# A change to a kernel

A Trainium2 kernel in raw Bass. Each change is traced through the code before it is run; then its result is given, and at the end why.

## The inputs

From the reference program:

~~~python
kernel_name = 'mk_xattn_ffn_d1_seqx_r4_7d4b97'
~~~

The reference program's inputs, by name, type and shape:

~~~text
x: float32 [4, 1024, 256]
ctx_1024: float32 [4, 77, 256]
mask_BxS2_bk0: bool [4, 77]
L0_xattn_Wq: float32 [256, 256]
L0_xattn_bq: float32 [256]
L0_xattn_Wk: float32 [256, 256]
L0_xattn_bk: float32 [256]
L0_xattn_Wv: float32 [256, 256]
L0_xattn_bv: float32 [256]
L0_xattn_Wo: float32 [256, 256]
L0_xattn_bo: float32 [256]
L0_ffn_Wr: float32 [256, 8]
L0_ffn_W1: float32 [8, 256, 1024]
L0_ffn_W2: float32 [8, 1024, 256]
~~~

## The kernel

This version passes the check below. Parts that the changes do not touch are left out, as marked.

~~~python
from contextlib import ExitStack
import numpy as np
import concourse.bass as bass
from concourse import mybir
from concourse.alu_op_type import AluOpType as ALU
F32 = mybir.dt.float32
BF16 = mybir.dt.bfloat16
I32 = mybir.dt.int32
U8 = mybir.dt.uint8
ACT = mybir.ActivationFunctionType
AX = mybir.AxisListType
P = 128
B, S, D = 4, 1024, 256
H = 16
DH = D // H
SK = 77
E, FF = 8, 1024
TOK = B * S
CAP = int(1.25 * TOK / E)
KD = D // P
HH = H // KD
TPG = 4
GT = TPG * P
NG = TOK // GT
GPB = S // GT
FC = FF // P
SC = CAP // P
MIN_TILES = 2
ROW = D + 4
MEAN, RSTD, GATE, TOKEN = D, D + 1, D + 2, D + 3
EPS = 1e-5
MASKED = -3.0e38
FAR = 65536.0
QUARTER = 32
HALF = 64
ROUNDS = 4
PIECES = 3
def wait(eng, sem, value):
    if value <= 0:
        return
    eng.wait_ge(sem, value)
def pipeline(step):
    def at(g):
        return g if 0 <= g < NG else None
    for g in range(-2, NG + 2):
        step(at(g + 2), at(g + 1), at(g), at(g - 1), at(g - 2))
def has(g):
    return g is not None
def next_expert(n):
    return n + 1 if n + 1 < E else None
def skipped_too(c, tiles):
    return 1 if c < tiles - 1 else SC - tiles + 1
def xattn_moe(nc, x, ctxT, mask, wqT, bq, wkT, bk, wvT, bv, woT, bo, wr, w1, w2, out):
    ctx = ExitStack()
    with ctx:
        def sb(name, shape, dt=F32):
            return ctx.enter_context(nc.sbuf_tensor(name, shape, dt))
        def sem(name):
            return ctx.enter_context(nc.semaphore(name))
        slots_dram = nc.dram_tensor("slot_rows", (E * CAP, ROW), F32, kind="Internal").ap()
        ident = sb("ident", [P, P])
        ident16 = sb("ident16", [P, P], BF16)
        before = sb("before", [P, P], BF16)
        ones = sb("ones", [P, P], BF16)
# ... lines 65 to 76 left out
        wr_sb = sb("wr_sb", [P, KD, E])
# ... lines 78 to 99 left out
        sums = sb("sums", [HALF, P])
        rsum = sb("rsum", [HALF, P])
        rows = [sb(f"rows{i}", [P, TPG, ROW]) for i in range(2)]
        t_sb = sb("t_sb", [P, TPG, D])
        tT = sb("tT", [P, KD, GT])
# ... lines 105 to 111 left out
        lgT = sb("lgT", [E, GT])
# ... lines 113 to 117 left out
        onehot = sb("onehot", [P, TPG, E], BF16)
        taken = sb("taken", [P, E], BF16)
        group_taken = sb("group_taken", [P, E])
        posm = sb("posm", [P, TPG, E])
# ... lines 122 to 131 left out
        attnU = shared[:, 2 * 4 * GT:].rearrange("p (r n) -> p r n", r=ROUNDS)
# ... lines 133 to 139 left out
        attnC = [attn_mem[:, i, :, :] for i in range(2)]
        recip = attn_mem[:, 2, :, :]
# ... lines 142 to 149 left out
        tps = ctx.enter_context(nc.psum_tensor("tps", [P, 4, 512], F32))
        nat = ctx.enter_context(nc.psum_tensor("nat", [P, 2, 512], F32))
        wk = [ctx.enter_context(nc.psum_tensor(f"wk{i}", [P, 512], F32)) for i in range(2)]
# ... lines 153 to 156 left out
        wq_loaded = sem("wq_loaded")
        w_attn_loaded = sem("w_attn_loaded")
        x_loaded = [sem(f"x_loaded{g}") for g in range(NG)]
        moved = [sem(f"moved{r}") for r in range(ROUNDS)]
        recip_spread = sem("recip_spread")
        slots_zeroed = sem("slots_zeroed")
        rows_free = sem("rows_free")
# ... lines 164 to 173 left out
        mask_ready = sem("mask_ready")
# ... lines 175 to 188 left out
        q_ready = sem("q_ready")
# ... lines 190 to 198 left out
        attnU_ready = sem("attnU_ready")
        rsum_ready = sem("rsum_ready")
        attn_ready = sem("attn_ready")
        proj_ps = sem("proj_ps")
        x1_ready = sem("x1_ready")
# ... lines 204 to 208 left out
        tT_ready = sem("tT_ready")
        lgT_ps = sem("lgT_ps")
        lgT_ready = sem("lgT_ready")
# ... lines 212 to 218 left out
        posm_ready = sem("posm_ready")
# ... lines 220 to 240 left out
        WQ_LOADS = 2
        ATTN_W_LOADS = 6
        K_LOADS = 3
        V_LOADS = 2
        MASK_LOADS = 1 + B
        MOVES = 16 * 5
        SPREADS = 16 * KD * TPG
        def group(g, j=0, n=TPG):
            return slice(TPG * g + j, TPG * g + j + n)
        def used_tiles(eng, n):
            return eng.value_load(tiles_used[0:1, n:n + 1], min_val=MIN_TILES, max_val=SC)
# ... lines 252 to 258 left out
        def _(sp):
            def load_x(g):
                sp.dma_start(x_sb[:, group(g), :], x_tiles[:, group(g), :]).then_inc(x_loaded[g], 16)
            sp.sem_inc(base_stored, 16)
            load_x(0)
            sp.dma_start(wq_sb[:, :, :], wqT.rearrange("(k p) n -> p k n", p=P)).then_inc(wq_loaded, 16)
            sp.dma_start(bq_sb[:, :], bq[:, :]).then_inc(wq_loaded, 16)
            load_x(1)
            for m in range(KD):
                for par in range(2):
                    sp.dma_start(wo_sb[par * HALF:(par + 1) * HALF, m, :], wo_parts[m, par]).then_inc(w_attn_loaded, 16)
            sp.dma_start(bo_sb[:, :], bo.rearrange("(a n) -> a n", a=1).broadcast_to([P, D])).then_inc(w_attn_loaded, 16)
            sp.dma_start(wr_sb[:, :, :], wr.rearrange("(k p) e -> p k e", p=P)).then_inc(w_attn_loaded, 16)
            for g in range(2, NG):
                load_x(g)
            sp.wait_ge(consts_set, 1)
            sp.dma_start(slots_dram.rearrange("(p s) r -> p s r", p=P),
                         zeros[:, None, :].broadcast_to([P, E * CAP // P, ROW])).then_inc(slots_zeroed, 16)
            def load_weights(n):
                sp.dma_start(w1_sb[n % 2][:, :, :], w1[n].rearrange("(k p) f -> p k f", p=P)).then_inc(w_loaded[n % 2], 16)
                sp.dma_start(w2_sb[n % 2][:, :, :], w2[n].rearrange("(c p) d -> p c d", p=P)).then_inc(w_loaded[n % 2], 16)
            def move(g, r):
                m, par = r // 2, r % 2
                wait(sp, attnU_ready, ROUNDS * g + r + 1)
                at = m * 32 + par * 16
                sp.dma_start(sums[at:at + 16, :], attnU[DH:P:QUARTER, r, :].rearrange("p (t n) -> p t n", t=TPG)
                             ).then_inc(moved[r], 16)
                wait(sp, proj_ps, 2 * (g - 1))
                for q in range(4):
                    to = par * HALF + q * DH
                    sp.dma_start(attnC[g % 2][to:to + DH, m, :], attnU[q * QUARTER:q * QUARTER + DH, r, :]).then_inc(moved[r], 16)
            def spread(g):
                wait(sp, rsum_ready, g + 1)
                wait(sp, attn_ready, KD * g)
                for m in range(KD):
                    for t in range(TPG):
                        sp.dma_start(recip[:, m, t * P:(t + 1) * P],
                                     rsum[m * 32 + t:m * 32 + 32:TPG, None, :].broadcast_to([HH, DH, P])
                                     ).then_inc(recip_spread, 16)
            def store_base(g):
                wait(sp, base_ready, g + 2)
                sp.dma_start(out_tiles[:, group(g), :], base[:, :, :]).then_inc(base_stored, 16)
            def load_slots(n):
                wait(sp, y_ready, SC * (n - 1))
                sp.dma_start(srow[n % 2], slots_dram[n * CAP:(n + 1) * CAP, :].rearrange("(s p) r -> p s r", p=P)
                             ).then_inc(srow_loaded[n % 2], 16)
            def step(a, n, c, r, o):
                if has(r):
                    move(r, 3)
                    spread(r)
                if c == 1:
                    load_weights(0)
                if c == 2:
                    load_weights(1)
                if has(o) and o > 0:
                    store_base(o - 1)
                if has(c):
                    for k in range(3):
                        move(c, k)
            pipeline(step)
            for par in range(2):
                sp.wait_ge(rows_sent[par], 16 * TOK // P // 2)
            for n in range(2):
                load_slots(n)
            store_base(NG - 1)
            for n in range(2, E):
                load_slots(n)
                load_weights(n)
            sp.wait_ge(base_stored, 16 * (NG + 1))
        @block.gpsimd
        def _(pool):
# ... lines 330 to 393 left out
            def free_rows(g):
                wait(pool, rows_sent[g % 2], 16 * TPG * (g // 2 + 1))
                pool.sem_inc(rows_free, 1)
# ... lines 397 to 447 left out
        def _(act):
# ... lines 449 to 456 left out
            def copy_xnT(g):
                for k in range(KD):
                    wait(act, xnT_ps, KD * g + k + 1)
                    act.copy(xnT[:, k, :], wk[k][:, :]).then_inc(xnT_ready, 1)
            def bias_query(g, m):
                wait(act, wq_loaded, 16 * WQ_LOADS)
                wait(act, q_ps, KD * g + m + 1)
                act.activation(qT[g % 2][:, m, :], wk[1][:, :], ACT.Identity, bias=bq_sb[:, m:m + 1]).then_inc(q_ready, 1)
            def copy_maxT(g):
                wait(act, maxT_ps, g + 1)
                act.copy(maxT[:, :], nat[:, 0, :]).then_inc(maxT_ready, 1)
            def exponentials(g, r):
                for i in range(2):
                    wait(act, scoresT_ps, 2 * (ROUNDS * g + r) + i + 1)
                    act.activation(probsT[0:SK, r % 2, 2 * i:2 * i + 2, :], tps[0:SK, 2 * i:2 * i + 2, :], ACT.Exp,
                                   bias=mask_key[:, g // GPB:g // GPB + 1]).then_inc(probsT_ready, 1)
            def copy_attn(g, r):
                wait(act, attn_ps, ROUNDS * g + r + 1)
                wait(act, moved[r], MOVES * g)
                act.copy(attnU[:, r, :], wk[1 if r < 2 else 0][:, :]).then_inc(attnU_ready, 1)
            def copy_tT(g):
                for k in range(KD):
                    wait(act, tT_ps, KD * g + k + 1)
                    act.copy(tT[:, k, :], wk[1 - k][:, :]).then_inc(tT_ready, 1)
            def step(a, n, c, r, o):
                if has(c):
                    copy_maxT(c)
                if has(o):
                    copy_tT(o)
                if c == 0:
                    act.wait_ge(mask_ready, 3)
                if has(c):
                    exponentials(c, 0)
                if has(n):
                    bias_query(n, 1)
                if has(o):
                    wait(act, lgT_ps, o + 1)
                    act.copy(lgT[:, :], wk[0][0:E, :]).then_inc(lgT_ready, 1)
                if has(c):
                    copy_attn(c, 0)
                    exponentials(c, 1)
                if has(o):
                    wait(act, lsh_ready, o + 1)
                    act.activation(lexp[:, :, :], lsh[:, :, :], ACT.Exp).then_inc(lexp_ready, 1)
                if has(c):
                    copy_attn(c, 1)
                    exponentials(c, 2)
                if has(a):
                    copy_xnT(a)
                if has(c):
                    copy_attn(c, 2)
                    exponentials(c, 3)
                if has(a):
                    bias_query(a, 0)
                if has(c):
                    copy_attn(c, 3)
            pipeline(step)
            def copy_tT_slots(n):
                for k in range(KD):
                    wait(act, tT_slots_ps, 3 * n + k + 1)
                    act.copy(tT_slots[n % 2][:, k, 0:4 * P], nat[:, k, :]).then_inc(tT_slots_ready, 1)
                wait(act, tT_slots_ps, 3 * n + 3)
                act.copy(tT_slots[n % 2][:, :, 4 * P:5 * P],
                         tps[:, 2, 0:KD * P].rearrange("p (k s) -> p k s", k=KD)).then_inc(tT_slots_ready, 1)
            def rectify_pair(n, i, tiles=None):
                wait(act, hidden_ps[0], SC * n + i + 1)
                act.activation(hidden[:, 4 * i:4 * i + 2, :], tps[:, 2 * i, :].rearrange("p (f s) -> p f s", f=2),
                               ACT.Relu).then_inc(hidden_ready[0], skipped_too(i, tiles) if tiles else 1)
            def rectify_low(n, c, tiles):
                wait(act, hidden_ps[0], SC * n + c + 1)
# ... lines 527 to 542 left out
        def _(dve):
# ... lines 544 to 559 left out
            def scale_keys():
                for m in range(KD):
                    dve.wait_ge(kT_ps, m + 1)
                    dve.tensor_scalar(kT[:, m, :], wk[m][:, 0:B * SK], bk_sb[:, m:m + 1], float(DH) ** -0.5,
                                      ALU.add, ALU.mult).then_inc(kT_ready, 1)
# ... lines 565 to 587 left out
            def row_maxima(g, k):
                j, m = k // KD, k % KD
                wait(dve, nat_ps, 2 * TPG * g + k + 1)
                if k == 0:
                    wait(dve, pieces_ready, g)
                dve.tensor_reduce(rowmax[:, j, :, m, :], nat_heads, AX.X, ALU.max).then_inc(rowmax_ready, 1)
            def split_maxima(g):
                flat = rowmax[:, :, :, :, :].rearrange("p t g m r -> p (t g) (m r)")
                rest = rest1[:, :, :, :, :].rearrange("p t g m r -> p (t g) (m r)")
                parts = max_nat[:, :, :].rearrange("p t (g c) -> p (t g) c", g=4)
                hi, mid, low = (parts[:, :, i * ROUNDS:(i + 1) * ROUNDS] for i in range(PIECES))
                wait(dve, rowmax_ready, 2 * TPG * (g + 1))
                wait(dve, maxT_ps, g)
                if g == 0:
                    dve.wait_ge(max_zeroed, 1)
                dve.tensor_copy(hi, flat).then_inc(piece_step, 1)
                wait(dve, piece_step, 3 * g + 1)
                dve.tensor_tensor(rest, flat, hi, ALU.subtract).then_inc(piece_step, 1)
                wait(dve, piece_step, 3 * g + 2)
                dve.tensor_copy(mid, rest).then_inc(piece_step, 1)
                wait(dve, piece_step, 3 * g + 3)
                dve.tensor_tensor(low, rest, mid, ALU.subtract).then_inc(pieces_ready, 1)
            def invert_sums(g):
                for r in range(ROUNDS):
                    wait(dve, moved[r], MOVES * (g + 1))
                wait(dve, recip_spread, SPREADS * g)
                dve.reciprocal(rsum[:, :], sums[:, :]).then_inc(rsum_ready, 1)
            def normalise_attn(g):
                wait(dve, recip_spread, SPREADS * (g + 1))
                for m in range(KD):
                    dve.tensor_tensor(attnC[g % 2][:, m, :], attnC[g % 2][:, m, :], recip[:, m, :], ALU.mult
                                      ).then_inc(attn_ready, 1)
            def add_residual(g, h):
                if h == 0:
                    wait(dve, xb_ready, g + 1)
                    wait(dve, rows_free, g + 1)
                    wait(dve, base_ready, g)
                wait(dve, proj_ps, 2 * g + h + 1)
                dve.tensor_tensor(rows[g % 2][:, 2 * h:2 * h + 2, 0:D], wk[0][:, :].rearrange("p (t d) -> p t d", t=2),
                                  x_sb[:, group(g, 2 * h, 2), :], ALU.add).then_inc(x1_ready, 1)
            def second_moments(g):
                r = rows[g % 2]
                wait(dve, x1_ready, 2 * g + 2)
                wait(dve, t_ready, g)
                for j in range(TPG):
                    last = dve.bn_stats(bn2[:, j, :], r[:, j, 0:D])
                last.then_inc(bn2_done, 1)
                wait(dve, bn2_done, g + 1)
                wait(dve, rstd2_step, 8 * g)
                for j in range(TPG):
                    last = dve.bn_aggr(mv2[:, j, :], bn2[:, j, :])
                last.then_inc(moments2, 1)
            def second_norm(g):
                r = rows[g % 2]
                wait(dve, rstd2_step, 8 * g + 8)
                wait(dve, tT_ps, KD * g)
                for j in range(TPG):
                    last = dve.tensor_scalar(t_sb[:, j, :], r[:, j, 0:D], r[:, j, MEAN:MEAN + 1], r[:, j, RSTD:RSTD + 1],
                                             ALU.subtract, ALU.mult)
                last.then_inc(t_ready, 1)
            def choose(g):
                logits = wk[1][:, 0:TPG * E].rearrange("p (t c) -> p t c", t=TPG)
                wait(dve, logits_ps, g + 1)
                dve.tensor_reduce(lmax[:, :], logits, AX.X, ALU.max).then_inc(choice_step, 1)
                wait(dve, choice_step, 3 * g + 1)
                dve.tensor_tensor(lsh[:, :, :], logits, lmax[:, :, None].broadcast_to([P, TPG, E]),
                                  ALU.subtract).then_inc(lsh_ready, 1)
                wait(dve, lsh_ready, g + 1)
                dve.scalar_tensor_tensor(cand[:, :, :], lsh[:, :, :], 0.0, rank[:, :, :], ALU.is_equal, ALU.mult
                                         ).then_inc(choice_step, 1)
                wait(dve, choice_step, 3 * g + 2)
                dve.tensor_reduce(cmax[:, :], cand[:, :, :], AX.X, ALU.max).then_inc(choice_step, 1)
                wait(dve, choice_step, 3 * g + 3)
                dve.tensor_tensor(onehot[:, :, :], cand[:, :, :], cmax[:, :, None].broadcast_to([P, TPG, E]),
                                  ALU.is_equal).then_inc(onehot_ready, 1)
            def masked_positions(g):
                wait(dve, prefix_ps, g + 1)
                dve.tensor_tensor(posm[:, :, :], wk[0][:, 0:TPG * E].rearrange("p (t e) -> p t e", t=TPG),
                                  onehot[:, :, :], ALU.mult).then_inc(posm_ready, 1)
                dve.tensor_reduce(group_taken[:, :], onehot[:, :, :].rearrange("p t e -> p e t"), AX.X, ALU.add)
            def place(g):
                r = rows[g % 2]
                wait(dve, lexp_ready, g + 1)
                dve.tensor_reduce(esum[:, :], lexp[:, :, :], AX.X, ALU.add)
                wait(dve, scales_ready, g + 1)
                dve.tensor_scalar(first[:, :], cmax[:, :], float(-CAP), float(E * CAP), ALU.mult, ALU.add).then_inc(place_step, 1)
                wait(dve, place_step, 3 * g + 1)
                dve.tensor_tensor(taken[:, :], taken[:, :], group_taken[:, :], ALU.add).then_inc(taken_ready, 1)
                dve.reciprocal(pmax[:, :], esum[:, :])
                dve.tensor_reduce(pos[:, :], posm[:, :, :], AX.X, ALU.add).then_inc(place_step, 1)
                wait(dve, place_step, 3 * g + 2)
                dve.tensor_scalar(keep[:, :], pos[:, :], float(CAP), None, ALU.is_lt)
                dve.tensor_scalar(past[:, :], pos[:, :], float(CAP), FAR, ALU.is_ge, ALU.mult)
                dve.tensor_tensor(slotf[:, :], first[:, :], pos[:, :], ALU.add).then_inc(place_step, 1)
                wait(dve, place_step, 3 * g + 3)
                dve.tensor_tensor(slot[g % 2][:, :], slotf[:, :], past[:, :], ALU.add)
                dve.tensor_tensor(r[:, :, GATE], pmax[:, :], keep[:, :], ALU.mult)
                dve.tensor_copy(r[:, :, TOKEN], token_no[:, group(g)]).then_inc(route_ready, 1)
            def step(a, n, c, r, o):
                if a == 0:
                    prepare_picks()
                if has(a):
                    first_moments(a)
                if a == 0:
                    scale_keys()
                    prepare_mask()
                    bias_values()
                if has(r):
                    invert_sums(r)
                if has(n):
                    row_maxima(n, 0)
                    row_maxima(n, 1)
                if has(r):
                    normalise_attn(r)
                if has(n):
                    row_maxima(n, 2)
                if has(r):
                    add_residual(r, 0)
                if has(o):
                    choose(o)
                if has(n):
                    row_maxima(n, 3)
                if has(r):
                    add_residual(r, 1)
                    second_moments(r)
                if has(n):
                    row_maxima(n, 4)
                if has(o):
                    masked_positions(o)
                if has(n):
                    row_maxima(n, 5)
                if has(o):
                    place(o)
                if has(n):
                    row_maxima(n, 6)
                if has(r):
                    second_norm(r)
                if has(n):
                    row_maxima(n, 7)
                    split_maxima(n)
            pipeline(step)
            def normalise_slots(n):
                r = srow[n % 2]
# ... lines 731 to 789 left out
        def _(pe):
# ... lines 791 to 805 left out
            def transpose_xn(g, c, r, o):
                wait(pe, xn_ready, g + 1)
                for k in range(KD):
                    if k == 0:
                        if has(o):
                            wait(pe, posm_ready, o + 1)
                        elif has(r):
                            wait(pe, x1_ready, 2 * r + 2)
                        else:
                            wait(pe, kT_ready, 1)
                    elif has(c):
                        wait(pe, attnU_ready, ROUNDS * c + 2)
                    else:
                        wait(pe, q_ready, KD * g)
                        wait(pe, kT_ready, KD)
                    for j in range(TPG):
                        last = pe.transpose(wk[k][:, j * P:(j + 1) * P], xn[:, j, k * P:(k + 1) * P], ident[:, :])
                    last.then_inc(xnT_ps, 1)
            def query(g, m, o):
                if m == 0:
                    wait(pe, wq_loaded, 16 * WQ_LOADS)
                    wait(pe, xnT_ready, KD * (g + 1))
                elif has(o):
                    wait(pe, tT_ready, KD * o + 1)
                else:
                    wait(pe, q_ready, KD * g + 1)
                for k in range(KD):
                    last = pe.matmul(wk[1][:, :], wq_sb[:, k, m * P:(m + 1) * P], xnT[:, k, :],
                                     start=(k == 0), stop=(k == KD - 1))
                last.then_inc(q_ps, 1)
            def natural_scores(g, k):
                j, m = k // KD, k % KD
                b = g // GPB
                wait(pe, q_ready, KD * g + (1 if k == 0 else KD))
                wait(pe, kblk_ready, KD * b + KD)
                wait(pe, rowmax_ready, 2 * TPG * g + k)
# ... lines 842 to 856 left out
            def transpose_maxima(g):
                wait(pe, pieces_ready, g + 1)
                for t in range(TPG):
                    last = pe.matmul(nat[:, 0, t * P:(t + 1) * P], max_nat[:, t, :], ident16[:, :], start=True, stop=True)
                last.then_inc(maxT_ps, 1)
            def scores(g, r):
                m, par = r // 2, r % 2
                b = g // GPB
                if r == 0:
                    wait(pe, maxT_ready, g + 1)
                    wait(pe, picks_ready, 3)
                wait(pe, probsT_ready, 2 * (ROUNDS * g + r))
                for q in range(4):
                    of = slice(q * QUARTER, (q + 1) * QUARTER)
                    pe.matmul(tps[0:SK, q, :], kblk[of, b, m, (q % 2) * 2 + par, :], qT[g % 2][of, m, :],
                              start=True, stop=False)
                for q in range(4):
                    of = slice(q * QUARTER, (q + 1) * QUARTER)
                    last = pe.matmul(tps[0:SK, q, :], minus_piece[of, r, :], maxT[of, :], start=False, stop=True)
                    if q % 2:
                        last.then_inc(scoresT_ps, 1)
            def weigh_values(g, r, a, n, r_, o):
                m, par = r // 2, r % 2
                if r == 0:
                    if has(n):
                        wait(pe, q_ready, KD * n + KD)
                    elif has(o):
                        wait(pe, tT_ready, KD * o + 1)
                if r == 1:
                    if has(o):
                        wait(pe, lsh_ready, o + 1)
                    else:
                        wait(pe, attnU_ready, ROUNDS * g + 1)
                if r == 2:
                    if has(a):
                        wait(pe, xnT_ready, KD * a + 1)
                    elif has(o):
                        wait(pe, posm_ready, o + 1)
                    elif has(r_):
                        wait(pe, x1_ready, 2 * r_ + 2)
                if r == 3:
                    wait(pe, attnU_ready, ROUNDS * g + 3)
                wait(pe, probsT_ready, 2 * (ROUNDS * g + r) + 2)
                bank = wk[1 if r < 2 else 0]
                for q in range(4):
                    h = m * HH + 2 * q + par
                    last = pe.matmul(bank[q * QUARTER:(q + 1) * QUARTER, :], v_ones[:, g // GPB, h, :], probsT[0:SK, r % 2, q, :],
                                     start=True, stop=True)
                last.then_inc(attn_ps, 1)
            def project(g, h, o):
                if h == 0:
                    wait(pe, attn_ready, KD * (g + 1))
                    if has(o):
                        wait(pe, lgT_ready, o + 1)
                else:
                    wait(pe, x1_ready, 2 * g + 1)
                for j in range(2):
                    for m in range(KD):
                        at = (2 * h + j) * P
                        last = pe.matmul(wk[0][:, j * D:(j + 1) * D], attnC[g % 2][:, m, at:at + P],
                                         wo_sb[:, m, :], start=(m == 0), stop=(m == KD - 1))
                last.then_inc(proj_ps, 1)
            def transpose_t(g, n, r):
                wait(pe, t_ready, g + 1)
                for k in range(KD):
                    if k == 0 and has(n):
                        wait(pe, q_ready, KD * n + 1)
                    if k == 1 and has(r):
                        wait(pe, attnU_ready, ROUNDS * (r + 1))
                    for j in range(TPG):
                        last = pe.transpose(wk[1 - k][:, j * P:(j + 1) * P], t_sb[:, j, k * P:(k + 1) * P], ident[:, :])
                    last.then_inc(tT_ps, 1)
            def router_logits(g):
                wait(pe, tT_ready, KD * (g + 1))
                for k in range(KD):
                    last = pe.matmul(wk[0][0:E, :], wr_sb[:, k, :], tT[:, k, :], start=(k == 0), stop=(k == KD - 1))
                last.then_inc(lgT_ps, 1)
            def transpose_logits(g, c):
                wait(pe, lgT_ready, g + 1)
                if has(c):
                    wait(pe, attnU_ready, ROUNDS * c + 1)
                for j in range(TPG):
                    last = pe.transpose(wk[1][:, j * E:(j + 1) * E], lgT[:, j * P:(j + 1) * P], ident[0:E, 0:E])
                last.then_inc(logits_ps, 1)
            def count_before(g, r):
                wait(pe, onehot_ready, g + 1)
                wait(pe, taken_ready, g + 1)
                if has(r):
                    wait(pe, x1_ready, 2 * r + 2)
                pe.matmul(wk[0][:, 0:TPG * E], before[:, :], onehot[:, :, :], start=True, stop=False)
                for j in range(TPG):
                    pe.matmul(wk[0][:, j * E:(j + 1) * E], ones[:, :], taken[:, :], start=False, stop=False)
                for j in range(1, TPG):
                    for i in range(j):
                        last = pe.matmul(wk[0][:, j * E:(j + 1) * E], ones[:, :], onehot[:, i, :], start=False,
                                         stop=(j == TPG - 1 and i == j - 1))
                last.then_inc(prefix_ps, 1)
            def step(a, n, c, r, o):
                if a == 0:
                    keys()
                    pe.wait_ge(ident_ready, 1)
                if has(o):
                    transpose_t(o, n, r)
                if has(c):
                    scores(c, 0)
                if has(n):
                    query(n, 1, o)
                    if n == 0:
                        values()
                    natural_scores(n, 0)
                if has(o):
                    router_logits(o)
                if has(n):
                    natural_scores(n, 1)
                if has(c):
                    weigh_values(c, 0, a, n, r, o)
                    scores(c, 1)
                if has(n):
                    natural_scores(n, 2)
                if has(r):
                    if r == 0:
                        pe.wait_ge(w_attn_loaded, 16 * ATTN_W_LOADS)
                    project(r, 0, o)
                if has(o):
                    transpose_logits(o, c)
                if has(n):
                    natural_scores(n, 3)
                if has(r):
                    project(r, 1, o)
                if has(c):
                    weigh_values(c, 1, a, n, r, o)
                    scores(c, 2)
                if has(n):
                    natural_scores(n, 4)
                if has(o):
                    count_before(o, r)
                if has(n):
                    natural_scores(n, 5)
                if has(a):
                    transpose_xn(a, c, r, o)
                if has(n):
                    natural_scores(n, 6)
                if has(c):
                    weigh_values(c, 2, a, n, r, o)
                    scores(c, 3)
                if has(n):
                    natural_scores(n, 7)
                if has(a):
                    query(a, 0, o)
                if has(c):
                    weigh_values(c, 3, a, n, r, o)
                if has(n):
                    transpose_maxima(n)
            pipeline(step)
            def transpose_slots(n):
                wait(pe, t_slots_ready, n + 1)
                wait(pe, tT_slots_ready, 3 * n)
# ... lines 1014 to 1071 left out
def kernel(x, ctx_1024, mask_BxS2_bk0, L0_xattn_Wq, L0_xattn_bq, L0_xattn_Wk, L0_xattn_bk, L0_xattn_Wv, L0_xattn_bv,
# ... lines 1073 to 1087 left out
    args = [nc.dram_tensor(name, a.shape, mybir.dt.from_np(a.dtype), kind="ExternalInput").ap() for name, a in arrays.items()]
    args.append(nc.dram_tensor("out_x", (B, S, D), F32, kind="ExternalOutput").ap())
# ... lines 1090 to 1093 left out
~~~

## The check

Each version is built for the chip and then run in the instruction-level simulator with its race detector on. The run must end, and the outputs must be finite and agree with the reference within bounds. A version can fail by a data race, a semaphore race, a deadlock, NaN or inf, wrong values, a read of memory that it has not written, or a refusal by the build. The simulator fills memory that was never written with NaN and refuses most reads of bytes that still belong to an earlier tile.

## Change 1, to the kernel above

~~~diff
--- before.py
+++ after.py
@@ -58,6 +58,8 @@
         def sem(name):
             return ctx.enter_context(nc.semaphore(name))
         slots_dram = nc.dram_tensor("slot_rows", (E * CAP, ROW), F32, kind="Internal").ap()
+        strips_dram = nc.dram_tensor("strips", (2, ROUNDS, P, GT), F32, kind="Internal").ap()
+        rsum_dram = nc.dram_tensor("inverse_sums", (HALF, P), F32, kind="Internal").ap()
         ident = sb("ident", [P, P])
         ident16 = sb("ident16", [P, P], BF16)
         before = sb("before", [P, P], BF16)
@@ -157,7 +159,10 @@
         wq_loaded = sem("wq_loaded")
         w_attn_loaded = sem("w_attn_loaded")
         x_loaded = [sem(f"x_loaded{g}") for g in range(NG)]
-        moved = [sem(f"moved{r}") for r in range(ROUNDS)]
+        strip_stored = [sem(f"strip_stored{r}") for r in range(ROUNDS)]
+        packed = sem("packed")
+        sums_loaded = sem("sums_loaded")
+        rsum_stored = sem("rsum_stored")
         recip_spread = sem("recip_spread")
         slots_zeroed = sem("slots_zeroed")
         rows_free = sem("rows_free")
@@ -243,8 +248,6 @@
         K_LOADS = 3
         V_LOADS = 2
         MASK_LOADS = 1 + B
-        MOVES = 16 * 5
-        SPREADS = 16 * KD * TPG
         def group(g, j=0, n=TPG):
             return slice(TPG * g + j, TPG * g + j + n)
         def used_tiles(eng, n):
@@ -277,24 +280,29 @@
             def load_weights(n):
                 sp.dma_start(w1_sb[n % 2][:, :, :], w1[n].rearrange("(k p) f -> p k f", p=P)).then_inc(w_loaded[n % 2], 16)
                 sp.dma_start(w2_sb[n % 2][:, :, :], w2[n].rearrange("(c p) d -> p c d", p=P)).then_inc(w_loaded[n % 2], 16)
-            def move(g, r):
+            def store_strips(g, r):
+                wait(sp, attnU_ready, ROUNDS * g + r + 1)
+                sp.dma_start(strips_dram[g % 2, r], attnU[:, r, :]).then_inc(strip_stored[r], 16)
+            def pack_strips(g, r):
                 m, par = r // 2, r % 2
-                wait(sp, attnU_ready, ROUNDS * g + r + 1)
-                at = m * 32 + par * 16
-                sp.dma_start(sums[at:at + 16, :], attnU[DH:P:QUARTER, r, :].rearrange("p (t n) -> p t n", t=TPG)
-                             ).then_inc(moved[r], 16)
+                wait(sp, strip_stored[r], 16 * (g + 1))
                 wait(sp, proj_ps, 2 * (g - 1))
-                for q in range(4):
-                    to = par * HALF + q * DH
-                    sp.dma_start(attnC[g % 2][to:to + DH, m, :], attnU[q * QUARTER:q * QUARTER + DH, r, :]).then_inc(moved[r], 16)
+                sp.dma_start(attnC[g % 2][par * HALF:(par + 1) * HALF, m, :],
+                             strips_dram[g % 2, r].rearrange("(q x) n -> q x n", q=4)[:, 0:DH, :]).then_inc(packed, 16)
+            def load_sums(g):
+                wait(sp, rsum_ready, g)
+                for r in range(ROUNDS):
+                    wait(sp, strip_stored[r], 16 * (g + 1))
+                sp.dma_start(sums[:, :], strips_dram[g % 2].rearrange("r (q x) n -> r q x n", q=4)[:, :, DH, :]
+                             ).then_inc(sums_loaded, 16)
             def spread(g):
                 wait(sp, rsum_ready, g + 1)
+                sp.dma_start(rsum_dram, rsum[:, :]).then_inc(rsum_stored, 16)
+                wait(sp, rsum_stored, 16 * (g + 1))
                 wait(sp, attn_ready, KD * g)
+                by_row = rsum_dram.rearrange("(m x t) n -> x m (t n)", m=KD, t=TPG)
                 for m in range(KD):
-                    for t in range(TPG):
-                        sp.dma_start(recip[:, m, t * P:(t + 1) * P],
-                                     rsum[m * 32 + t:m * 32 + 32:TPG, None, :].broadcast_to([HH, DH, P])
-                                     ).then_inc(recip_spread, 16)
+                    sp.dma_start(recip[:, m, :], by_row[:, m, :][:, None, :].broadcast_to([HH, DH, GT])).then_inc(recip_spread, 16)
             def store_base(g):
                 wait(sp, base_ready, g + 2)
                 sp.dma_start(out_tiles[:, group(g), :], base[:, :, :]).then_inc(base_stored, 16)
@@ -303,18 +311,20 @@
                 sp.dma_start(srow[n % 2], slots_dram[n * CAP:(n + 1) * CAP, :].rearrange("(s p) r -> p s r", p=P)
                              ).then_inc(srow_loaded[n % 2], 16)
             def step(a, n, c, r, o):
-                if has(r):
-                    move(r, 3)
-                    spread(r)
                 if c == 1:
                     load_weights(0)
                 if c == 2:
                     load_weights(1)
+                if has(r):
+                    spread(r)
                 if has(o) and o > 0:
                     store_base(o - 1)
                 if has(c):
-                    for k in range(3):
-                        move(c, k)
+                    for k in range(ROUNDS):
+                        store_strips(c, k)
+                        if k == ROUNDS - 1:
+                            load_sums(c)
+                        pack_strips(c, k)
             pipeline(step)
             for par in range(2):
                 sp.wait_ge(rows_sent[par], 16 * TOK // P // 2)
@@ -472,44 +482,45 @@
                                    bias=mask_key[:, g // GPB:g // GPB + 1]).then_inc(probsT_ready, 1)
             def copy_attn(g, r):
                 wait(act, attn_ps, ROUNDS * g + r + 1)
-                wait(act, moved[r], MOVES * g)
-                act.copy(attnU[:, r, :], wk[1 if r < 2 else 0][:, :]).then_inc(attnU_ready, 1)
+                wait(act, strip_stored[r], 16 * g)
+                act.copy(attnU[:, r, :], wk[1 if r == 2 else 0][:, :]).then_inc(attnU_ready, 1)
             def copy_tT(g):
                 for k in range(KD):
                     wait(act, tT_ps, KD * g + k + 1)
                     act.copy(tT[:, k, :], wk[1 - k][:, :]).then_inc(tT_ready, 1)
             def step(a, n, c, r, o):
-                if has(c):
-                    copy_maxT(c)
+                if c == 0:
+                    act.wait_ge(mask_ready, 3)
+                if has(c):
+                    exponentials(c, 0)
+                if has(n):
+                    bias_query(n, 1)
+                if has(c):
+                    copy_attn(c, 0)
                 if has(o):
                     copy_tT(o)
-                if c == 0:
-                    act.wait_ge(mask_ready, 3)
-                if has(c):
-                    exponentials(c, 0)
-                if has(n):
-                    bias_query(n, 1)
+                if has(c):
+                    exponentials(c, 1)
                 if has(o):
                     wait(act, lgT_ps, o + 1)
-                    act.copy(lgT[:, :], wk[0][0:E, :]).then_inc(lgT_ready, 1)
-                if has(c):
-                    copy_attn(c, 0)
-                    exponentials(c, 1)
+                    act.copy(lgT[:, :], wk[1][0:E, :]).then_inc(lgT_ready, 1)
+                if has(c):
+                    copy_attn(c, 1)
+                    exponentials(c, 2)
                 if has(o):
                     wait(act, lsh_ready, o + 1)
                     act.activation(lexp[:, :, :], lsh[:, :, :], ACT.Exp).then_inc(lexp_ready, 1)
                 if has(c):
-                    copy_attn(c, 1)
-                    exponentials(c, 2)
-                if has(a):
-                    copy_xnT(a)
-                if has(c):
                     copy_attn(c, 2)
                     exponentials(c, 3)
                 if has(a):
+                    copy_xnT(a)
+                if has(c):
+                    copy_attn(c, 3)
+                if has(n):
+                    copy_maxT(n)
+                if has(a):
                     bias_query(a, 0)
-                if has(c):
-                    copy_attn(c, 3)
             pipeline(step)
             def copy_tT_slots(n):
                 for k in range(KD):
@@ -608,12 +619,12 @@
                 wait(dve, piece_step, 3 * g + 3)
                 dve.tensor_tensor(low, rest, mid, ALU.subtract).then_inc(pieces_ready, 1)
             def invert_sums(g):
-                for r in range(ROUNDS):
-                    wait(dve, moved[r], MOVES * (g + 1))
-                wait(dve, recip_spread, SPREADS * g)
+                wait(dve, sums_loaded, 16 * (g + 1))
+                wait(dve, rsum_stored, 16 * g)
                 dve.reciprocal(rsum[:, :], sums[:, :]).then_inc(rsum_ready, 1)
             def normalise_attn(g):
-                wait(dve, recip_spread, SPREADS * (g + 1))
+                wait(dve, recip_spread, 16 * KD * (g + 1))
+                wait(dve, packed, 16 * ROUNDS * (g + 1))
                 for m in range(KD):
                     dve.tensor_tensor(attnC[g % 2][:, m, :], attnC[g % 2][:, m, :], recip[:, m, :], ALU.mult
                                       ).then_inc(attn_ready, 1)
@@ -662,7 +673,7 @@
                                   ALU.is_equal).then_inc(onehot_ready, 1)
             def masked_positions(g):
                 wait(dve, prefix_ps, g + 1)
-                dve.tensor_tensor(posm[:, :, :], wk[0][:, 0:TPG * E].rearrange("p (t e) -> p t e", t=TPG),
+                dve.tensor_tensor(posm[:, :, :], wk[1][:, 0:TPG * E].rearrange("p (t e) -> p t e", t=TPG),
                                   onehot[:, :, :], ALU.mult).then_inc(posm_ready, 1)
                 dve.tensor_reduce(group_taken[:, :], onehot[:, :, :].rearrange("p t e -> p e t"), AX.X, ALU.add)
             def place(g):
@@ -692,39 +703,40 @@
                     scale_keys()
                     prepare_mask()
                     bias_values()
+                if has(o):
+                    second_norm(o)
+                if has(n):
+                    row_maxima(n, 0)
                 if has(r):
                     invert_sums(r)
                 if has(n):
-                    row_maxima(n, 0)
                     row_maxima(n, 1)
+                    row_maxima(n, 2)
                 if has(r):
                     normalise_attn(r)
                 if has(n):
-                    row_maxima(n, 2)
+                    row_maxima(n, 3)
+                if has(o):
+                    choose(o)
+                if has(n):
+                    row_maxima(n, 4)
                 if has(r):
                     add_residual(r, 0)
-                if has(o):
-                    choose(o)
-                if has(n):
-                    row_maxima(n, 3)
+                if has(n):
+                    row_maxima(n, 5)
+                    row_maxima(n, 6)
                 if has(r):
                     add_residual(r, 1)
-                    second_moments(r)
-                if has(n):
-                    row_maxima(n, 4)
+                if has(n):
+                    row_maxima(n, 7)
                 if has(o):
                     masked_positions(o)
                 if has(n):
-                    row_maxima(n, 5)
+                    split_maxima(n)
+                if has(r):
+                    second_moments(r)
                 if has(o):
                     place(o)
-                if has(n):
-                    row_maxima(n, 6)
-                if has(r):
-                    second_norm(r)
-                if has(n):
-                    row_maxima(n, 7)
-                    split_maxima(n)
             pipeline(step)
             def normalise_slots(n):
                 r = srow[n % 2]
@@ -807,26 +819,26 @@
                 wait(pe, xn_ready, g + 1)
                 for k in range(KD):
                     if k == 0:
-                        if has(o):
-                            wait(pe, posm_ready, o + 1)
-                        elif has(r):
+                        if has(r):
                             wait(pe, x1_ready, 2 * r + 2)
+                        elif has(c):
+                            wait(pe, attnU_ready, ROUNDS * c + 2)
                         else:
                             wait(pe, kT_ready, 1)
+                    elif has(o):
+                        wait(pe, posm_ready, o + 1)
                     elif has(c):
-                        wait(pe, attnU_ready, ROUNDS * c + 2)
+                        wait(pe, attnU_ready, ROUNDS * c + 3)
                     else:
                         wait(pe, q_ready, KD * g)
                         wait(pe, kT_ready, KD)
                     for j in range(TPG):
                         last = pe.transpose(wk[k][:, j * P:(j + 1) * P], xn[:, j, k * P:(k + 1) * P], ident[:, :])
                     last.then_inc(xnT_ps, 1)
-            def query(g, m, o):
+            def query(g, m):
                 if m == 0:
                     wait(pe, wq_loaded, 16 * WQ_LOADS)
                     wait(pe, xnT_ready, KD * (g + 1))
-                elif has(o):
-                    wait(pe, tT_ready, KD * o + 1)
                 else:
                     wait(pe, q_ready, KD * g + 1)
                 for k in range(KD):
@@ -875,39 +887,37 @@
                     last = pe.matmul(tps[0:SK, q, :], minus_piece[of, r, :], maxT[of, :], start=False, stop=True)
                     if q % 2:
                         last.then_inc(scoresT_ps, 1)
-            def weigh_values(g, r, a, n, r_, o):
+            def weigh_values(g, r, a, o):
                 m, par = r // 2, r % 2
                 if r == 0:
-                    if has(n):
-                        wait(pe, q_ready, KD * n + KD)
-                    elif has(o):
-                        wait(pe, tT_ready, KD * o + 1)
+                    wait(pe, attnU_ready, ROUNDS * g)
                 if r == 1:
                     if has(o):
+                        wait(pe, tT_ready, KD * (o + 1))
+                    wait(pe, attnU_ready, ROUNDS * g + 1)
+                if r == 2:
+                    if has(o):
                         wait(pe, lsh_ready, o + 1)
-                    else:
-                        wait(pe, attnU_ready, ROUNDS * g + 1)
-                if r == 2:
+                if r == 3:
                     if has(a):
                         wait(pe, xnT_ready, KD * a + 1)
-                    elif has(o):
-                        wait(pe, posm_ready, o + 1)
-                    elif has(r_):
-                        wait(pe, x1_ready, 2 * r_ + 2)
-                if r == 3:
-                    wait(pe, attnU_ready, ROUNDS * g + 3)
+                    elif g > 0:
+                        wait(pe, x1_ready, 2 * g)
+                    wait(pe, attnU_ready, ROUNDS * g + 2)
                 wait(pe, probsT_ready, 2 * (ROUNDS * g + r) + 2)
-                bank = wk[1 if r < 2 else 0]
+                bank = wk[1 if r == 2 else 0]
                 for q in range(4):
                     h = m * HH + 2 * q + par
                     last = pe.matmul(bank[q * QUARTER:(q + 1) * QUARTER, :], v_ones[:, g // GPB, h, :], probsT[0:SK, r % 2, q, :],
                                      start=True, stop=True)
                 last.then_inc(attn_ps, 1)
-            def project(g, h, o):
+            def project(g, h, c, o):
                 if h == 0:
                     wait(pe, attn_ready, KD * (g + 1))
-                    if has(o):
-                        wait(pe, lgT_ready, o + 1)
+                    if has(c):
+                        wait(pe, attnU_ready, ROUNDS * c + 2)
+                    elif has(o):
+                        wait(pe, tT_ready, KD * (o + 1))
                 else:
                     wait(pe, x1_ready, 2 * g + 1)
                 for j in range(2):
@@ -916,97 +926,104 @@
                         last = pe.matmul(wk[0][:, j * D:(j + 1) * D], attnC[g % 2][:, m, at:at + P],
                                          wo_sb[:, m, :], start=(m == 0), stop=(m == KD - 1))
                 last.then_inc(proj_ps, 1)
-            def transpose_t(g, n, r):
+            def transpose_t(g, n, c, r):
                 wait(pe, t_ready, g + 1)
                 for k in range(KD):
-                    if k == 0 and has(n):
-                        wait(pe, q_ready, KD * n + 1)
-                    if k == 1 and has(r):
-                        wait(pe, attnU_ready, ROUNDS * (r + 1))
+                    if k == 0:
+                        if has(n):
+                            wait(pe, q_ready, KD * n + 2)
+                        elif has(c):
+                            wait(pe, attnU_ready, ROUNDS * c - 1)
+                        wait(pe, posm_ready, g)
+                    elif has(c):
+                        wait(pe, attnU_ready, ROUNDS * c + 1)
+                    else:
+                        wait(pe, attnU_ready, ROUNDS * NG)
+                        wait(pe, x1_ready, 2 * (g + 1))
                     for j in range(TPG):
                         last = pe.transpose(wk[1 - k][:, j * P:(j + 1) * P], t_sb[:, j, k * P:(k + 1) * P], ident[:, :])
                     last.then_inc(tT_ps, 1)
             def router_logits(g):
                 wait(pe, tT_ready, KD * (g + 1))
                 for k in range(KD):
-                    last = pe.matmul(wk[0][0:E, :], wr_sb[:, k, :], tT[:, k, :], start=(k == 0), stop=(k == KD - 1))
+                    last = pe.matmul(wk[1][0:E, :], wr_sb[:, k, :], tT[:, k, :], start=(k == 0), stop=(k == KD - 1))
                 last.then_inc(lgT_ps, 1)
-            def transpose_logits(g, c):
+            def transpose_logits(g):
                 wait(pe, lgT_ready, g + 1)
-                if has(c):
-                    wait(pe, attnU_ready, ROUNDS * c + 1)
                 for j in range(TPG):
                     last = pe.transpose(wk[1][:, j * E:(j + 1) * E], lgT[:, j * P:(j + 1) * P], ident[0:E, 0:E])
                 last.then_inc(logits_ps, 1)
-            def count_before(g, r):
+            def count_before(g, c):
                 wait(pe, onehot_ready, g + 1)
                 wait(pe, taken_ready, g + 1)
-                if has(r):
-                    wait(pe, x1_ready, 2 * r + 2)
-                pe.matmul(wk[0][:, 0:TPG * E], before[:, :], onehot[:, :, :], start=True, stop=False)
+                if has(c):
+                    wait(pe, attnU_ready, ROUNDS * c + 3)
+                pe.matmul(wk[1][:, 0:TPG * E], before[:, :], onehot[:, :, :], start=True, stop=False)
                 for j in range(TPG):
-                    pe.matmul(wk[0][:, j * E:(j + 1) * E], ones[:, :], taken[:, :], start=False, stop=False)
+                    pe.matmul(wk[1][:, j * E:(j + 1) * E], ones[:, :], taken[:, :], start=False, stop=False)
                 for j in range(1, TPG):
                     for i in range(j):
-                        last = pe.matmul(wk[0][:, j * E:(j + 1) * E], ones[:, :], onehot[:, i, :], start=False,
+                        last = pe.matmul(wk[1][:, j * E:(j + 1) * E], ones[:, :], onehot[:, i, :], start=False,
                                          stop=(j == TPG - 1 and i == j - 1))
                 last.then_inc(prefix_ps, 1)
             def step(a, n, c, r, o):
                 if a == 0:
                     keys()
                     pe.wait_ge(ident_ready, 1)
-                if has(o):
-                    transpose_t(o, n, r)
                 if has(c):
                     scores(c, 0)
                 if has(n):
-                    query(n, 1, o)
+                    query(n, 1)
                     if n == 0:
                         values()
                     natural_scores(n, 0)
+                if has(c):
+                    weigh_values(c, 0, a, o)
+                if has(n):
+                    natural_scores(n, 1)
+                if has(o):
+                    transpose_t(o, n, c, r)
+                if has(c):
+                    scores(c, 1)
+                if has(n):
+                    natural_scores(n, 2)
                 if has(o):
                     router_logits(o)
-                if has(n):
-                    natural_scores(n, 1)
-                if has(c):
-                    weigh_values(c, 0, a, n, r, o)
-                    scores(c, 1)
-                if has(n):
-                    natural_scores(n, 2)
+                if has(c):
+                    weigh_values(c, 1, a, o)
+                if has(n):
+                    natural_scores(n, 3)
+                if has(c):
+                    scores(c, 2)
+                if has(o):
+                    transpose_logits(o)
+                if has(n):
+                    natural_scores(n, 4)
                 if has(r):
                     if r == 0:
                         pe.wait_ge(w_attn_loaded, 16 * ATTN_W_LOADS)
-                    project(r, 0, o)
+                    project(r, 0, c, o)
+                if has(n):
+                    natural_scores(n, 5)
+                if has(c):
+                    weigh_values(c, 2, a, o)
+                    scores(c, 3)
+                if has(n):
+                    natural_scores(n, 6)
+                if has(r):
+                    project(r, 1, c, o)
+                if has(n):
+                    natural_scores(n, 7)
                 if has(o):
-                    transpose_logits(o, c)
-                if has(n):
-                    natural_scores(n, 3)
-                if has(r):
-                    project(r, 1, o)
-                if has(c):
-                    weigh_values(c, 1, a, n, r, o)
-                    scores(c, 2)
-                if has(n):
-                    natural_scores(n, 4)
-                if has(o):
-                    count_before(o, r)
-                if has(n):
-                    natural_scores(n, 5)
+                    count_before(o, c)
                 if has(a):
                     transpose_xn(a, c, r, o)
-                if has(n):
-                    natural_scores(n, 6)
-                if has(c):
-                    weigh_values(c, 2, a, n, r, o)
-                    scores(c, 3)
-                if has(n):
-                    natural_scores(n, 7)
+                if has(c):
+                    weigh_values(c, 3, a, o)
+                if has(n):
+                    transpose_maxima(n)
                 if has(a):
-                    query(a, 0, o)
-                if has(c):
-                    weigh_values(c, 3, a, n, r, o)
-                if has(n):
-                    transpose_maxima(n)
+                    query(a, 0)
             pipeline(step)
             def transpose_slots(n):
                 wait(pe, t_slots_ready, n + 1)
~~~

### Trace

1. Diff inventory, in order.
   - DRAM: `strips_dram` (2, 4, 128, 512) and `rsum_dram` (64, 128) are added.
   - Semaphores: `moved[r]` gives way to `strip_stored[r]`, `packed`, `sums_loaded` and `rsum_stored`; `MOVES` and `SPREADS` go.
   - SP: `move` becomes `store_strips`, `pack_strips` and `load_sums`; `spread` goes through DRAM; `step` is reordered.
   - ACT: `copy_attn` reads `wk[1]` only for r == 2; `step` is reordered; `copy_maxT` moves to stage n.
   - DVE: new waits in `invert_sums` and `normalise_attn`; `masked_positions` reads `wk[1]`; `second_norm` moves to stage o, `second_moments` after `split_maxima`.
   - PE: bank guards and order change for `wk[0]` and `wk[1]`; router logits and prefix counts move to `wk[1]`.

2. Shapes.
   - `load_sums` reads [4, 4, 512] into `sums` [64, 128], 8192 elements each. Row r*16 + q*4 + t equals the old `at = m * 32 + par * 16` plus q*4 + t.
   - `pack_strips` reads [4, 16, 512] into 64 partitions; partition par*64 + q*16 + x matches the old `to`.
   - `by_row[:, m, :]` is [8, 512], broadcast to 8*16 = 128 partitions, with x = par*4 + q as before. The values and destinations agree.

3. Does `strips_dram[g % 2]` get overwritten while group g-2 is still read? At c = g, SP first runs `spread(g-1)`, whose `wait(sp, rsum_ready, g + 1)` with its argument g-1 needs `invert_sums(g-1)`. DVE reaches that after `normalise_attn(g-2)`, which waits on `packed`. `invert_sums(g-2)` waited on `sums_loaded`. The intended chain covers the buffer, provided that each `packed` wait means what it counts.

4. Bank `wk[0]`, middle step a=4, n=3, c=2, r=1, o=0.
   - `weigh_values(2,0)` waits attnU 8.
   - `transpose_t` k=1 waits 9, after the ACT copy of strip 0.
   - Round 1 waits tT 2.
   - `project(1,0)` waits attnU 10, and `project(1,1)` waits x1 3.
   - `transpose_xn` k=0 waits x1 4; round 3 waits xnT 9.
   - The next round 0 waits attnU 12.
   
   At the tail, with c absent, `transpose_t` k=1 waits attnU 32 and x1 2(g+1); the x1 count covers the preceding step's projection. Every reader is covered.

5. Bank `wk[1]`, same step.
   - `query(3,1)` waits q 7; `transpose_t` k=0 waits q 8.
   - Router logits wait tT 2, and transposed logits wait lgT 1.
   - Round 2 waits lsh 1, and the prefix count waits attnU 11.
   - `transpose_xn` k=1 waits posm 1; `query(4,0)` waits xnT 10.
   
   With o absent, PE has already passed q_ready KD*n+KD in `natural_scores(n,1)` before round 2. When n is absent, ROUNDS*c-1 names the previous step's round 2, and `wait(pe, posm_ready, g)` covers its prefix read. This bank also closes.

6. Can the earlier `copy_maxT(n)` overwrite `maxT` under `scores(c,3)`? It waits on `maxT_ps`, incremented by `transpose_maxima(n)`, which PE issues after `scores(c,3)`. The Trainium skill's tensor engine page states that matmuls start and complete in program order. `bias_query(a,0)` overwrites `qT[c % 2]` likewise only after `q_ps` from a later PE matmul.

7. Deadlock check.
   - ACT copies round 0 before `copy_tT`, as `transpose_t` k=1 requires.
   - DVE runs `row_maxima` 3 before `choose`, and PE issues natural score 3 before `transpose_logits`.
   - `add_residual(r,0)` precedes maximum 5, and PE issues projection 0 before natural score 5.
   - `masked_positions` precedes `split_maxima`; PE issues `count_before` before `transpose_maxima`.
   - `second_norm(g-1)` supplies the `t_ready` value g that `second_moments(g)` needs.
   
   No cycle shows among the printed streams. Pool's step, `natural_scores` and `values` are partly left out, so their internal placement is not settled here.

8. New semaphores, one at a time.
   - `strip_stored[r]`: group g+1's store needs `copy_attn(g+1,r)`, which waits 16*(g+1) first. One generation is in flight.
   - `sums_loaded`: `load_sums(g+1)` waits rsum_ready g+1, hence follows DVE's wait for group g.
   - `rsum_stored`: SP waits for each store before going on.
   - `recip_spread`: group g+1's DMAs wait attn_ready KD*(g+1), after `normalise_attn(g)` consumed the previous count.

9. `packed` remains. Its increments are `...[:, 0:DH, :]).then_inc(packed, 16)`, four per group, and its only printed wait is `wait(dve, packed, 16 * ROUNDS * (g + 1))`. For g=0 the wait is 64. Can group 1's first pack be issued before that wait has passed?
   - Step c=0 issues packs (0,0) to (0,3); nothing on SP waits for `packed`.
   - Step c=1, r=0: `spread(0)` waits rsum_ready 1, which needs `load_sums(0)` but not the packs; its attn_ready wait is 0.
   - `store_strips(1,0)` waits attnU_ready 5. ACT gives that after `weigh_values(1,0)`, which needs attnU 4, probsT and earlier PE work. PE has not reached `project(0,0)`, the consumer of `attn_ready`.
   - `pack_strips(1,0)` waits strip_stored[0] at 32 and proj_ps 2*(1-1) = 0. It can be issued.
   
   None of these follows `normalise_attn(0)` or a wait on `packed`.

10. Is queue order enough? The skill's DMA page says completion is not FIFO per issuing engine, and warns that two DMAs in flight on one semaphore can pass a wait early through the later one's engine completions. Here packs (0,0) to (0,2) give 48; pack (0,3) may have given 10 while `pack_strips(1,0)` gives 6. The sum is 64, so the count alone does not show that pack (0,3) has landed.

11. Does a middle group close it? For g=3, `pack_strips(4,0)` waits proj_ps 6, meaning groups 0 to 2 projected. `spread(3)` waits attn_ready 6, again groups 0 to 2. Group 3's normalisation is needed by neither. The last group, g=7, has no later pack, but groups 0 to 6 are all exposed. The removed `moved[r]` was kept to one generation by `wait(act, moved[r], MOVES * g)`; the replacement `wait(act, strip_stored[r], 16 * g)` covers the DRAM store only. The source of the fault is the ambiguous count.

12. Weighing. Bank rotation, shapes and stream order hold on the printed lines. The `packed` wait can be met by increments of two groups, already at g=0 against group 1. The missing ordering stands in the program itself. The forecast is a semaphore race on `packed`, with the dependent `attnC` data race ranked second.

Verdict before the run: it fails with a semaphore race (chance of passing: 17 in 100).

### Result

The version failed with a semaphore race.

~~~text
SemaphoreRace: SP (I-102) increments semaphore 117:packed from 64 to 80 and is not ordered after DVE (I-2170)'s wait for it >= 64, which can be met by SP (I-74) (incremented it to 16), SP (I-78) (incremented it to 32), SP (I-82) (incremented it to 48), SP (I-91) (incremented it to 64) and also by SP (I-78) (incremented it to 32), SP (I-82) (incremented it to 48), SP (I-91) (incremented it to 64) and this update: on hardware the wait may pass after either.
~~~

## Trying a fix

Steps 9 to 11 found this: DVE (I-2170)'s wait for `packed` >= 64 is group 0's, and SP (I-102)'s 64 to 80 is unordered after it. Adjacent groups need separate counts; parity semaphores suffice, since `wait(sp, proj_ps, 2 * (g - 1))` orders packs two groups apart.

~~~diff
--- before.py
+++ after.py
@@ -161,5 +161,5 @@
         x_loaded = [sem(f"x_loaded{g}") for g in range(NG)]
         strip_stored = [sem(f"strip_stored{r}") for r in range(ROUNDS)]
-        packed = sem("packed")
+        packed = [sem(f"packed{i}") for i in range(2)]
         sums_loaded = sem("sums_loaded")
         rsum_stored = sem("rsum_stored")
@@ -289,5 +289,5 @@
                 wait(sp, proj_ps, 2 * (g - 1))
                 sp.dma_start(attnC[g % 2][par * HALF:(par + 1) * HALF, m, :],
-                             strips_dram[g % 2, r].rearrange("(q x) n -> q x n", q=4)[:, 0:DH, :]).then_inc(packed, 16)
+                             strips_dram[g % 2, r].rearrange("(q x) n -> q x n", q=4)[:, 0:DH, :]).then_inc(packed[g % 2], 16)
             def load_sums(g):
                 wait(sp, rsum_ready, g)
@@ -625,5 +625,5 @@
             def normalise_attn(g):
                 wait(dve, recip_spread, 16 * KD * (g + 1))
-                wait(dve, packed, 16 * ROUNDS * (g + 1))
+                wait(dve, packed[g % 2], 16 * ROUNDS * (g // 2 + 1))
                 for m in range(KD):
                     dve.tensor_tensor(attnC[g % 2][:, m, :], attnC[g % 2][:, m, :], recip[:, m, :], ALU.mult
~~~

Group g+2's packs follow both projections of group g, which follow `normalise_attn(g)` and its wait. Each parity semaphore thus holds one unconsumed generation, and 64 * (g // 2 + 1) counts all four packs of each group of that parity. No wait is added, so no new cycle arises; one more semaphore is used. The main risk is a second fault in the reordered streams, above all against Pool's left-out step. The printed guards close, so passing is likely. Chance of passing: 87 in 100.

The patched version passed the check.

The run confirms that parity semaphores remove the race and that nothing else in the reordered streams fails the check, the forecast's risk in Pool's left-out step included; the patched version was not run on a chip. The patch cures the fault, adds no wait and keeps the whole change, at the price of one semaphore. An untested place to mend is `pack_strips`, with a wait on `attn_ready`, which would add order.

## Why change 1 failed

The message reports an increment that is not ordered after the wait, and the Trainium skill's DMA page gives the rule behind it: completion is not FIFO per issuing engine, and two DMAs in flight on one semaphore can fill each other's count. Before the change, ACT's wait on `moved[r]` held back the next group's strip until the present group's moves had landed.

The trace in hindsight. Steps 9 and 10 decided it, and the waits of 0, 1, 5 and 32 recount as stated. Step 10's split of 10 and 6 does not fit the printed patterns. By the same DMA page, the number of engines divides the slowest dimension of both access patterns. That dimension is 4 at the source of a pack, so a pack uses at most 4 engines and its semaphore gets at least 12 at once. The message shows the increments of the two groups mixed, with a whole earlier increment missing instead of part of the fourth pack. Step 11's range holds: NG = 4096 / 512 = 8, so groups 0 to 6 have a later pack. The `attnC` race ranked second is not in the message, and the patched version does not have it. The patched version changes only `packed`, so under this check it also settles step 7's open doubt about Pool and the left-out placements, and step 3's proviso on the `packed` waits.

To carry over. When per-round DMA semaphores are merged into one counter, check that every DMA of the next group is issued either after the consumer's wait for the present group or after all the DMAs which that wait counts have completed. With a double-buffered destination, a guard that reaches back two groups can leave two groups in flight on that counter.
